# A change to a kernel

A Trainium2 kernel in raw Bass. Each change is traced through the code before it is run; then its result is given, and at the end why.

## The inputs

From the reference program:

~~~python
kernel_name = 'mk_conv_attn_hybrid_d2_conv_nhwc768_r4_fec9df'
~~~

The reference program's inputs, by name, type and shape:

~~~text
x: float32 [4, 16, 16, 192]
L0_conv_gate_w: float32 [8, 192]
L0_conv_fc1_w: float32 [8, 512, 192]
L0_conv_fc1_b: float32 [8, 512]
L0_conv_fc2_w: float32 [8, 192, 512]
L0_conv_fc2_b: float32 [8, 192]
L0_conv_w1_w: float32 [512, 192]
L0_conv_w1_b: float32 [512]
L0_conv_w3_w: float32 [512, 192]
L0_conv_w3_b: float32 [512]
L0_conv_w2_w: float32 [192, 512]
L0_conv_w2_b: float32 [192]
L1_attn_w_qkv: float32 [576, 192]
L1_attn_w_out: float32 [192, 192]
L1_attn_b_out: float32 [192]
L1_ffn_w_gate: float32 [192, 16]
L1_ffn_expert_bias: float32 [16]
L1_ffn_wg: float32 [16, 192, 384]
L1_ffn_wu: float32 [16, 192, 384]
L1_ffn_wd: float32 [16, 384, 192]
L1_ffn_swg: float32 [192, 384]
L1_ffn_swu: float32 [192, 384]
L1_ffn_swd: float32 [384, 192]
~~~

## The kernel

This version passes the check below. Parts that the changes do not touch are left out, as marked.

~~~python
from contextlib import ExitStack
import numpy as np
import concourse.bass as bass
from concourse import mybir
ALU = mybir.AluOpType
ACT = mybir.ActivationFunctionType
AXX = mybir.AxisListType.X
F32 = mybir.dt.float32
F32R = mybir.dt.float32r
I32 = mybir.dt.int32
U32 = mybir.dt.uint32
P = 128
IMAGES, TOKENS_IMG = 4, 256
T = IMAGES * TOKENS_IMG
NT = T // P
C = 192
CH = 96
NCH = C // CH
GROUP = C // 32
HEADS, D = 12, 16
HG = 32
HPC = P // HG
HC = HEADS // HPC
QKC = 2 * HC
# ... lines 25 to 27 left out
NB0 = TOPK * T // P + E0 - 1
NB1 = TOPK * T // P + E1 - 1
OUT_OF_BOUNDS = 4096
C_IDENT = 0
# ... lines 32 to 34 left out
C_MASK = C_IOTA + P
C_TOK1 = C_MASK + TOKENS_IMG
C_BLK = C_TOK1 + NT
C_SUBT = C_BLK + NB1 + 1
C_SUM = C_SUBT + NT * E1
C_LOW = C_SUM + HPC
C_ALL = C_LOW + 1
def constants():
# ... lines 43 to 49 left out
    k = np.arange(TOKENS_IMG)
    c[:, C_MASK:C_MASK + TOKENS_IMG] = np.where(n[:, None] % 64 == k[None, :] % 64, 0.5, 1.0)
# ... lines 52 to 55 left out
    c[:, C_SUM:C_SUM + HPC] = n[:, None] == n[None, 0:HPC] * HG + D
    c[:, C_LOW] = -1.0 * (n % HG >= D)
# ... lines 58 to 60 left out
        self.l, self.E, self.NB, self.I, self.IC, self.hid = n, experts, blocks, inner, inner // P, hid
# ... lines 62 to 98 left out
def build(nc, d, out):
    with ExitStack() as ctx:
        def sb(name, shape, dt=F32):
            return ctx.enter_context(nc.sbuf_tensor(name, shape, dt))
        def sem(name):
            return ctx.enter_context(nc.semaphore(name))
        bank = ctx.enter_context(nc.psum_tensor("bank", [P, 8, 512], F32))
        xn_rows = [nc.dram_tensor(f"xn_rows{l}", [T, C], F32).ap() for l in range(2)]
        sum0 = nc.dram_tensor("sum0", [T, C], F32).ap()
# ... lines 108 to 110 left out
        ident = const[:, C_IDENT:C_IDENT + P]
# ... lines 112 to 114 left out
        mask = const[:, C_MASK:C_MASK + TOKENS_IMG]
        tok1 = const[:, C_TOK1:C_TOK1 + NT]
        blk_start = const[:, C_BLK:C_BLK + NB1 + 1]
        sum_row = const[:, C_SUM:C_SUM + HPC]
        minus_low = const[:, C_LOW:C_LOW + 1]
        ones = sb("ones", [P, P])
        with nc.sbuf_tensor("w_first", [P, E1 * NCH * 2 * I1], F32) as w_first:
# ... lines 122 to 129 left out
        hid0 = w_first[:, o:o + (I0 // P) * T].rearrange("p (i t) -> p i t", t=T)
        o += (I0 // P) * T
        x_t = w_first[0:CH, o:o + NCH * T].rearrange("p (k t) -> p k t", t=T)
        o += NCH * T
# ... lines 134 to 137 left out
        a -= NT * HEADS * HG
        v_tok = w_first[:, a:a + NT * HEADS * HG].rearrange("p (j h d) -> p j h d", j=NT, h=HEADS)
# ... lines 140 to 142 left out
        a -= HC * C
        wo = w_first[:, a:a + HC * C].rearrange("p (k c) -> p k c", k=HC)
        a -= HC * TOKENS_IMG
        o_t = w_first[:, a:a + HC * TOKENS_IMG].rearrange("p (k t) -> p k t", k=HC)
        a -= 2 * TOKENS_IMG
        o_raw = w_first[:, a:a + 2 * TOKENS_IMG].rearrange("p (k t) -> p k t", k=2)
        behind = a_end - a
        a -= 3 * HC * T
        sb("before_attention", [P, a])
        q_parts = sb("q_parts", [P, HC, T], F32R)
        k_high = sb("k_high", [P, HC, T], F32R)
        k_low = sb("k_low", [P, HC, T], F32R)
# ... lines 155 to 158 left out
        def w_parts(k, c, m):
            o = NCH * QKC * P + k * C if c is None else (k * QKC + c) * P
# ... lines 161 to 165 left out
        MIDDLE = (a + 3 * HC * T) // per_expert
        comb_t = w_second[0:E0 + 1, E0 * (I0 // P) * C:E0 * (I0 // P) * C + T]
        with nc.sbuf_tensor("scratch", [P, 4096], F32) as scratch:
            pass
        with nc.sbuf_tensor("xn_high", [P, NCH, T], F32R) as xn_high:
            with nc.sbuf_tensor("xn_low", [P, NCH, T], F32R) as xn_low:
# ... lines 172 to 175 left out
        def scratch_at(o, *dims):
            n = int(np.prod(dims))
            ap = scratch[:, o:o + n]
            return ap.rearrange("p (a b) -> p a b", a=dims[0]) if len(dims) == 2 else ap.rearrange(
                "p (a b c) -> p a b c", a=dims[0], b=dims[1])
        x_tok = sb("x_tok", [P, NT, C])
        xn_tok = sb("xn_tok", [P, NT, C])
# ... lines 183 to 189 stand in the diff
        chan_dev = sb("chan_dev", [CH, NCH * IMAGES])
        grp_rstd = sb("grp_rstd", [CH, NCH * IMAGES])
        tok_stats = sb("tok_stats", [P, NT, 6])
        tok_mv = sb("tok_mv", [P, NT, 2])
        tok_rstd = sb("tok_rstd", [P, NT])
# ... lines 195 to 210 left out
        before = sb("before", [P, NT + 1, E1])
# ... lines 212 to 225 left out
        slot_tok = sb("slot_tok", [P, NB1 + 1], I32)
        slot_w = sb("slot_w", [P, NB1 + 1])
        rows = [sb(f"rows{i}", [P, C]) for i in range(2)]
        rows_t = sb("rows_t", [CH + 1, NCH, P])
        act_h = sb("act_h", [P, I0])
# ... lines 231 to 247 stand in the diff
            "out_w_loaded", "gate1_loaded", "shared1_loaded", "gate_up_loaded", "down_loaded"))
        s_x = [sem(f"x_loaded_chunk{k}") for k in range(NCH)]
        s_qkvw, w_high_ready, w_low_ready, xn_low_ready = (
            sem("qkv_w_loaded"), sem("qkv_w_high_ready"), sem("qkv_w_low_ready"), sem("xn_low_ready"))
# ... lines 252 to 265 left out
        for l, (E, NB, I) in enumerate(((E0, NB0, I0), (E1, NB1, I1))):
# ... lines 267 to 270 left out
        sc_ps, nmax_ready, e1_ready, att_ready = (
            sem("scores_in_psum"), sem("neg_max_ready"), sem("exp_ready"), sem("att_ready"))
        att_t_ps, p2_ready, av_ps = sem("att_t_in_psum"), sem("p2_ready"), sem("av_in_psum")
        o_raw_ready, sums_ps, inv_ready, wide_ready, spread_ps = (
            sem("o_raw_ready"), sem("sums_in_psum"), sem("inverse_sums_ready"), sem("inverse_sums_repeated"),
# ... lines 276 to 281 stand in the diff
                n[0] += 1
                ins.then_inc(s, 1)
            def join():
                eng.wait_ge(s, n[0])
            def go(ins):
                step(ins)
# ... lines 288 to 304 stand in the diff
        plan = {
            0: ([0, ("shared", 1, 0), ("shared", 2, 1), "rows", 3, "count", 4, "rank", 5, "expert", 6, 7, "slots",
                 "comb"],
                [0, 1, "top2", 2, "pads", 3, "ended", 4, "blocks", 5, "places", "expert", 6, "slots", "comb", 7]),
# ... lines 309 to 315 left out
        def bc(ap, axis, shape):
            return ap.unsqueeze(axis).to_broadcast(shape)
        block = ctx.enter_context(nc.Block())
        @block.sync
        def _(sp):
            for k in range(NCH):
                sp.dma_start(x_t[:, k], d["x_t"][:, k]).then_inc(s_x[k], 16)
            sp.dma_start(const[:, 0:C_TRI], d["const"][:, 0:C_TRI]).then_inc(s_const, 16)
            sp.dma_start(gate_w[0][:], d["gate0"]).then_inc(s_gate0, 16)
            sp.dma_start(w13, d["w13"]).then_inc(s_w13, 16)
            sp.dma_start(b13[:], d["b13"]).then_inc(s_w13, 16)
            sp.dma_start(const[:, C_TRI:], d["const"][:, C_TRI:]).then_inc(s_tables, 16)
            sp.dma_start(w2, d["w2"]).then_inc(s_sh0, 16)
            sp.dma_start(b2[0:E0, :], d["fc2_b"]).then_inc(s_sh0, 16)
            sp.dma_start(b2[E0:E0 + 1, :], d["w2_b"]).then_inc(s_sh0, 16)
            sp.dma_start(x_tok[:], by_tile(d["x"])).then_inc(x_tok_in, 16)
            sp.dma_start(fc1[0:CH], d["fc1"]).then_inc(s_fc1, 16)
            sp.dma_start(fc1[CH:CH + 1, :, 1, :], d["fc1_b"]).then_inc(s_fc1, 16)
            sp.dma_start(fc2, d["fc2"]).then_inc(s_fc2, 16)
            sp.wait_ge(tp_out, NT // 2)
            sp.dma_start(by_tile(xn_rows[0]), xn_tok[:]).then_inc(xn_stored, 16)
            sp.dma_start(wqkv[:, 0:NCH * QKC * P], d["wqk"].rearrange("p k c m -> p (k c m)")).then_inc(s_qkvw, 16)
            sp.dma_start(wqkv[:, NCH * QKC * P:], d["wv"].rearrange("p k c -> p (k c)")).then_inc(s_qkvw, 16)
            sp.dma_start(gate_w[1][0:CH], d["gate1"]).then_inc(s_gate1, 16)
            sp.dma_start(gate_w[1][CH:CH + 1, 1, :], d["bias1"]).then_inc(s_gate1, 16)
            sp.dma_start(sh1[:], d["sh1"]).then_inc(s_sh1, 16)
            sp.dma_start(sh1d[:], d["sh1d"]).then_inc(s_sh1, 16)
            for j in range(NT):
                sp.wait_ge(L0.sh_y_ready, j + 1)
                sp.dma_start(sum0[j * P:(j + 1) * P], y_sh[j % 2][:]).then_inc(L0.sh_stored[j % 2], 16)
            sp.wait_ge(L0.added, 16 * NB0)
            for half in range(2):
                t = slice(half * NT // 2, (half + 1) * NT // 2)
                sp.dma_start(x_tok[:, t], by_tile(sum0)[:, t]).then_inc(sum_ready[half], 16)
            sp.wait_ge(L0.y_ps, NB0)
            sp.dma_start(wo, d["wo"]).then_inc(s_attw, 16)
# ... lines 352 to 358 stand in the diff
            sp.dma_start(by_tile(xn_rows[1]), xn_tok[:]).then_inc(xn_stored, 16)
            for e in range(MIDDLE, E1 - 1):
                sp.dma_start(wg_up[:, e], d["gate_up"][:, e]).then_inc(s_w1a, 16)
            for j in range(NT):
                if j == NT // 2:
                    sp.dma_start(wg_up[:, E1 - 1], d["gate_up"][:, E1 - 1]).then_inc(s_w1a, 16)
                sp.wait_ge(L1.sh_y_ready, j + 1)
                sp.dma_start(out[j * P:(j + 1) * P], y_sh[j % 2][:]).then_inc(L1.sh_stored[j % 2], 16)
            sp.wait_ge(L1.added, 16 * NB1)
        def pool_blocks(pool, L, target):
            pool.wait_ge(L.slots_ready, 1)
            pool.wait_ge(xn_stored, 16 * (L.l + 1))
            def gather(b):
                pool.indirect_dma_start(
                    rows[b % 2][:], None, xn_rows[L.l],
                    bass.IndirectOffsetOnAxis(slot_tok[:, b:b + 1].bitcast(U32), 0),
                    bounds_check=T - 1, oob_is_err=False).then_inc(L.rows_in[b % 2], 16)
            def add(b):
# ... lines 377 to 379 left out
                pool.indirect_dma_start(
                    target, bass.IndirectOffsetOnAxis(slot_tok[:, b:b + 1].bitcast(U32), 0), y[b % 2][:], None,
                    bounds_check=T - 1, oob_is_err=False, compute_op=ALU.add).then_inc(L.added, 16)
# ... lines 383 to 395 left out
        def _(pool):
            fills = [(ones[:], 1.0), (rows[0][:], 0.0), (rows[1][:], 0.0), (comb[:, :, E0:E0 + 1], 1.0),
                     (xn_t[CH:CH + 1, 1, :], 1.0), (rows_t[CH:CH + 1, 1, :], 1.0),
                     (v_tok[:, :, :, D:HG], 0.0), (v_tok[:, :, :, D:D + 1], 1.0),
                     (before[:, 0, :], 0.0)]
            for n, (ap, v) in enumerate(fills):
                nc.gpsimd.memset(ap, v).then_inc(pool_c, 1)
# ... lines 403 to 415 stand in the diff
        def act_norm_transposes(act, which, pairs):
            for n in pairs:
                act.wait_ge(tp_ps, which * (NT // 2) + n + 1)
                src = bank[:, tp_bank(which, n), :]
                if which == 0:
                    ins = nc.scalar.copy(xn_tok[:, 2 * n:2 * n + 2, :],
                                         src[:, 0:2 * C].rearrange("p (j c) -> p j c", c=C))
                else:
                    ins = nc.scalar.copy((xn_high if which == 1 else xn_t)[0:CH, :, 2 * n * P:(2 * n + 2) * P],
                                         src[0:CH].rearrange("p (k t) -> p k t", k=NCH))
# ... lines 426 to 430 left out
        def act_shared(act, L, s):
# ... lines 432 to 435 left out
            if L.l == 0:
                ins = nc.scalar.activation(g_sh[s % 2][:], bank[:, 4 + s % 2, :], ACT.Gelu,
                                           bias=b13[:, 0, ic:ic + 1])
            else:
                ins = nc.scalar.activation(g_sh[s % 2][:], bank[:, 4 + s % 2, :], ACT.Silu)
# ... lines 441 to 463 left out
        def _(act):
            act.wait_ge(var_ready, 1)
            nc.scalar.sqrt(grp_rstd[:], grp_rstd[:]).then_inc(std_ready, 1)
            for s in range(2 * L0.IC):
                act_shared(act, L0, s)
                if s == 2:
                    act_norm_transposes(act, 0, range(NT // 2))
                    act.wait_ge(L0.gap_ready, 1)
                    nc.scalar.activation(gap_e[:], gap[:], ACT.Exp).then_inc(L0.gap_exp, 1)
# ... lines 473 to 478 left out
            for n in range(2 * QKC):
# ... lines 480 to 483 left out
                if c < HC:
                    if n >= 2:
                        act.wait_ge(parts_ready, n - 1)
                    ins = nc.scalar.copy(q_high[n % 2][:].bitcast(F32R), bank[:, n % 6, :])
                else:
# ... lines 489 to 521 stand in the diff
            act_shared(act, L1, 0)
            act_norm_transposes(act, 2, (2, 3))
            for s in range(1, 2 * L1.IC):
                act_shared(act, L1, s)
                if s == 1:
                    act.wait_ge(L1.gap_ready, 1)
                    nc.scalar.activation(gap_e[:], gap[:], ACT.Exp).then_inc(L1.gap_exp, 1)
            act_blocks(act, L1)
        @block.vector
        def _(dve):
            v = nc.vector
            step, join, go = chained(dve, dve_c)
            for k in range(NCH):
                dve.wait_ge(s_x[k], 16)
                for img in range(IMAGES):
                    step(v.bn_stats(chan_stats[:, k * IMAGES + img, :],
                                    x_t[:, k, img * TOKENS_IMG:(img + 1) * TOKENS_IMG]))
            join()
            for n in range(NCH * IMAGES):
                v.bn_aggr(chan_mv[:, n, :], chan_stats[:, n, :]).then_inc(chan_ready, 1)
            dve.wait_ge(gmean_ps, 1)
            go(v.tensor_copy(grp_mean[:], bank[0:CH, 0, 0:NCH * IMAGES]))
            go(v.tensor_tensor(chan_dev[:], chan_mv[:, :, 0], grp_mean[:], ALU.subtract))
            go(v.tensor_tensor(chan_dev[:], chan_dev[:], chan_dev[:], ALU.mult))
            v.tensor_tensor(chan_dev[:], chan_dev[:], chan_mv[:, :, 1], ALU.add).then_inc(dev_ready, 1)
            dve.wait_ge(gvar_ps, 1)
            v.tensor_scalar(grp_rstd[:], bank[0:CH, 0, 64:64 + NCH * IMAGES], 1e-5, None, ALU.add
                            ).then_inc(var_ready, 1)
            dve.wait_ge(std_ready, 1)
            go(v.reciprocal(grp_rstd[:], grp_rstd[:]))
            for img in range(IMAGES):
                for k in range(NCH):
                    n = k * IMAGES + img
                    span = slice(img * TOKENS_IMG, (img + 1) * TOKENS_IMG)
                    v.tensor_scalar(xn_t[0:CH, k, span], x_t[:, k, span], grp_mean[:, n:n + 1],
                                    grp_rstd[:, n:n + 1], ALU.subtract, ALU.mult).then_inc(xn_t_ready, 1)
            def route(L, stage):
                E, NBP = L.E, L.NB + 1
                if stage == "top2":
                    dve.wait_ge(L.logits_ps, 2)
                    lg = logit[:, :, 0:E]
                    go(v.tensor_copy(lg, bank[:, 3, 0:NT * E].rearrange("p (j e) -> p j e", e=E)))
# ... lines 564 to 570 left out
                    go(v.tensor_copy(choice[:], top8i[:, :, 0:TOPK]))
                    dve.wait_ge(s_tables, 16)
                    iota_e = bc(iota[:, 0:E], 1, [P, NT, E])
                    for k in range(TOPK):
                        step(v.tensor_tensor(picked[:, k, :, 0:E], iota_e,
                                             bc(choice[:, :, k], 2, [P, NT, E]), ALU.is_equal))
                    join()
                    go(v.tensor_tensor(at_pick[:, :, 0:E], picked[:, 0, :, 0:E], picked[:, 1, :, 0:E], ALU.add))
                    dve.wait_ge(filled, 1)
                    for j in range(NT):
                        ins = v.tensor_tensor(before[:, j + 1, 0:E], before[:, j, 0:E], at_pick[:, j, 0:E], ALU.add)
                        if j < NT - 1:
                            go(ins)
                    ins.then_inc(L.prefix_ready, 1)
                    dve.wait_ge(L.gap_exp, 1)
                    go(v.tensor_scalar(gap_1[:], gap_e[:], 1.0, None, ALU.add))
                    go(v.reciprocal(weight[:, 0, :], gap_1[:]))
                    go(v.tensor_tensor(weight[:, 1, :], gap_e[:], weight[:, 0, :], ALU.mult))
                    if L.l == 0:
                        w = [bc(weight[:, k, :], 2, [P, NT, E]) for k in range(TOPK)]
                        go(v.tensor_tensor(comb_a[:], picked[:, 0, :, 0:E], w[0], ALU.mult))
                        go(v.tensor_tensor(comb[:, :, 0:E], picked[:, 1, :, 0:E], w[1], ALU.mult))
                        v.tensor_tensor(comb[:, :, 0:E], comb[:, :, 0:E], comb_a[:], ALU.add
                                        ).then_inc(L.comb_ready, 1)
                elif stage == "pads":
                    dve.wait_ge(L.count_ps, 1)
                    go(v.tensor_scalar(count_i[0:E], bank[0:E, 3, 256:257], float(P - 1), None, ALU.add))
                    go(v.tensor_scalar(count_i2[0:E], count_i[0:E], 7, 7, ALU.arith_shift_right,
                                       ALU.arith_shift_left))
                    go(v.tensor_copy(padded[0:E], count_i2[0:E]))
                    v.tensor_scalar(padded_b[0:E], ones[0:E, :], padded[0:E, 0:1], None, ALU.mult
                                    ).then_inc(L.pads_ready, 1)
                elif stage == "ended":
                    dve.wait_ge(L.rank_ps, 1)
                    go(v.tensor_copy(padded[0:E], bank[0:E, 3, 260:261]))
# ... lines 606 to 608 left out
                    for k in range(TOPK):
                        go(v.tensor_tensor(at_pick[:, :, 0:E], picked[:, k, :, 0:E], rank, ALU.mult))
                        go(v.tensor_reduce(slot[:, k, :], at_pick[:, :, 0:E], AXX, ALU.add))
                    go(v.tensor_copy(slot_i[:], slot[:].rearrange("p k j -> p (k j)")))
# ... lines 613 to 615 left out
                    go(v.tensor_copy(slot_f[:], slot_j[:]))
                elif stage == "expert":
                    dve.wait_ge(L.expert_ps, 1)
                    for g, size in enumerate(L.sizes):
                        v.tensor_scalar(blk_weights[:, g, 0:NBP], bank[0:1, 3, 264:264 + NBP], float(E - 1),
                                        float(size), ALU.min, ALU.mult).then_inc(L.expert_ready, 1)
                elif stage == "blocks":
                    n = TOPK * NT
                    go(v.tensor_tensor(eq_blk[:, :, 0:NBP], bc(iota[:, 0:NBP], 1, [P, n, NBP]),
                                       bc(slot_f[:, 1, :], 2, [P, n, NBP]), ALU.is_equal))
                    go(v.tensor_copy(weight_high[:].bitcast(F32R), weight[:]))
                    go(v.tensor_tensor(weight_low[:], weight[:], weight_high[:], ALU.subtract))
                    for k in range(TOPK):
                        s = slice(k * NT, (k + 1) * NT)
                        for part, value in enumerate((tok1, weight_high[:, k, :], weight_low[:, k, :])):
                            v.tensor_tensor(in_blk[:, s, part, 0:NBP], eq_blk[:, s, 0:NBP],
                                            bc(value, 2, [P, NT, NBP]), ALU.mult).then_inc(L.in_blk_ready, 1)
                elif stage == "places":
# ... lines 634 to 637 left out
                elif stage == "slots":
                    dve.wait_ge(L.slots_ps, 1)
                    sm = bank[:, 6, 0:3 * NBP].rearrange("p (w b) -> p w b", w=3)
                    go(v.tensor_scalar(empty[:, 0:NBP], sm[:, 0], 0.0, float(OUT_OF_BOUNDS), ALU.is_equal, ALU.mult))
                    go(v.tensor_copy(slot_w[:, 0:NBP], sm[:, 1]))
# ... lines 643 to 646 left out
                    dve.sem_inc(L.slots_ready, 1)
                elif stage == "comb":
# ... lines 649 to 652 left out
            def shared(L, s):
# ... lines 654 to 659 left out
                dst = L.hid[half][:, ic, :]
                if L.l == 0:
                    ins = v.scalar_tensor_tensor(dst, bank[:, 1 + s % 2, :], b13[:, 1, ic:ic + 1],
                                                 g_sh[s % 2][:], ALU.add, ALU.mult)
                else:
                    ins = v.tensor_tensor(dst, bank[:, 1 + s % 2, :], g_sh[s % 2][:], ALU.mult)
# ... lines 666 to 685 left out
            def product(L, b):
                dve.wait_ge(L.up_ps, b + 1)
                dve.wait_ge(L.gate_act, b + 1)
                v.tensor_tensor(act_h[:, 0:I1], bank[:, 6, 0:I1], act_g[:], ALU.mult).then_inc(L.hid_ready, 1)
            def result(L, b, u, first=False):
# ... lines 691 to 693 left out
                v.tensor_scalar(y[u][:], bank[:, 1, 0:C], slot_w[:, bass.ds(b, 1)], None, ALU.mult
# ... lines 695 to 715 left out
            def ln_stats(half):
                tiles = range(half * NT // 2, (half + 1) * NT // 2)
                for j in tiles:
                    step(v.bn_stats(tok_stats[:, j, :], x_tok[:, j, :]))
                join()
                for j in tiles:
                    step(v.bn_aggr(tok_mv[:, j, :], tok_stats[:, j, :]))
                join()
                t = slice(tiles[0], tiles[-1] + 1)
                v.tensor_scalar(tok_rstd[:, t], tok_mv[:, t, 1], 1e-5, None, ALU.add).then_inc(var_ready, 1)
            def ln_rows(which, half):
                tiles = range(half * NT // 2, (half + 1) * NT // 2)
                t = slice(tiles[0], tiles[-1] + 1)
                dve.wait_ge(std_ready, 2 * which + half)
                go(v.reciprocal(tok_rstd[:, t], tok_rstd[:, t]))
                for j in tiles:
                    v.tensor_scalar(xn_tok[:, j, :], x_tok[:, j, :], tok_mv[:, j, 0:1], tok_rstd[:, j:j + 1],
                                    ALU.subtract, ALU.mult).then_inc(xn_tok_ready, 1)
            def stage(L, s):
                if isinstance(s, int):
                    shared(L, s)
                elif s[0] == "y":
# ... lines 738 to 744 left out
            for half in range(2):
                dve.wait_ge(sum_ready[half], 16)
                ln_stats(half)
                ln_rows(1, half)
# ... lines 749 to 755 left out
            for n in range(2 * QKC):
# ... lines 757 to 761 left out
                if c < HC:
                    ins = v.scalar_tensor_tensor(q_parts[:, c, span], q_high[n % 2][:], minus_low,
                                                 bank[:, n % 6, :], ALU.mult, ALU.add)
                else:
# ... lines 766 to 774 stand in the diff
            dve.wait_ge(filled, 1)
            for n in range(NT // 2):
                dve.wait_ge(v_ps, n + 1)
# ... lines 778 to 792 stand in the diff
                dve.wait_ge(sums_ps, c + 1)
# ... lines 794 to 826 stand in the diff
            shared(L1, 1)
            for s in plan[1][1]:
                stage(L1, s)
            blocks(L1)
        @block.tensor
        def _(pe):
            def tile(j):
                return slice(j * P, (j + 1) * P)
            def route(L, stage):
                E, NBP = L.E, L.NB + 1
# ... lines 837 to 840 left out
                elif stage == "rank":
# ... lines 842 to 844 left out
                    dst = bank[:, 7, 0:NT * E].rearrange("p (j e) -> p j e", e=E)
                    subt = const[0:E, C_SUBT:C_SUBT + NT * E1].rearrange("p (j e) -> p j e", e=E1)[:, :, 0:E]
                    pe.matmul(dst, tri, at_pick[:, :, 0:E], start=True, stop=False)
                    pe.matmul(dst, ones[:], before[:, 0:NT, 0:E], start=False, stop=False)
                    pe.matmul(dst, padded_b[0:E, :], subt, start=False, stop=True)
                    pe.matmul(bank[0:E, 3, 260:261], subt[:, 0, :], padded[0:E, :], start=True, stop=False)
                    pe.matmul(bank[0:E, 3, 260:261], ident[0:E, 0:E], padded[0:E, :], start=False, stop=True
                              ).then_inc(L.rank_ps, 1)
                elif stage == "expert":
# ... lines 854 to 856 left out
                elif stage == "slots":
# ... lines 858 to 862 left out
                    dst = bank[:, 6, 0:3 * NBP].rearrange("p (w b) -> p w b", w=3)
                    for m in range(n):
                        ins = pe.matmul(dst, at_place[:, m, :], in_blk[:, m, :, 0:NBP],
                                        start=(m == 0), stop=(m == n - 1))
                    ins.then_inc(L.slots_ps, 1)
                elif stage == "comb":
                    pe.wait_ge(L.comb_ready, 1)
                    for half in range(2):
                        for j in range(NT // 2):
                            ins = pe.transpose(bank[0:E0 + 1, 7 * half, tile(j)],
                                               comb[:, half * NT // 2 + j, :], ident)
                        ins.then_inc(L.comb_ps, 1)
            def logits(L, j):
                rows_k = CH + 1 if L.l else CH
                for k in range(NCH):
                    kr = rows_k if k == 1 else CH
                    ins = pe.matmul(bank[:, 3, j * L.E:(j + 1) * L.E], xn_t[0:kr, k, tile(j)],
# ... lines 880 to 882 left out
            def shared(L, s, gate_half=None):
                if gate_half is not None:
# ... lines 885 to 887 left out
                for g, (bk, done) in enumerate(((4, L.sh_a_ps), (1, L.sh_c_ps))):
                    if s >= 2:
                        pe.wait_ge(L.sh_g_ready if g == 0 else L.sh_h_ready, s - 1)
                    for k in range(NCH):
                        ins = pe.matmul(bank[:, bk + s % 2, :], w[:, k, g, ic * P:(ic + 1) * P],
                                        xn_t[0:CH, k, half * HALF:(half + 1) * HALF],
                                        start=(k == 0), stop=(k == NCH - 1))
                    ins.then_inc(done, 1)
                    if gate_half is not None:
# ... lines 897 to 901 left out
            def out_tile(L, j):
# ... lines 903 to 911 left out
                dst = bank[:, out_bank(L, j), 0:C]
                if L.l == 0:
                    pe.wait_ge(L.comb_out, 2)
                    pe.matmul(dst, comb_t[:, tile(j)], b2[:], start=True, stop=False)
                for ic in range(L.IC):
                    ins = pe.matmul(dst, L.hid[half][:, ic, tile(j % (NT // 2))], w[:, ic, :],
                                    start=(L.l == 1 and ic == 0), stop=(ic == L.IC - 1))
                ins.then_inc(L.sh_y_ps, 1)
            def rows_transpose(L, b, u, n):
                pe.wait_ge(L.rows_in[u], (n + 1) * 16)
                for k in range(NCH):
                    ins = pe.transpose(bank[0:CH, 0, tile(k)], rows[u][:, k * CH:(k + 1) * CH], ident)
                ins.then_inc(L.rows_t_ps, 1)
            def weights(L, b, g):
                tensor, size = (w_first, w_second)[g], L.sizes[g]
                start = pe.value_load(blk_weights[0:1, g, bass.ds(b, 1)], min_val=0, max_val=(L.E - 1) * size)
                def part(rows, o, n):
                    return tensor[0:rows, o:o + (L.E - 1) * size + n][:, bass.ds(start, n)]
                return part
# ... lines 931 to 944 left out
            def hid_transpose(L, b):
                pe.wait_ge(L.hid_ready, b + 1)
                for ic in range(L.IC):
                    ins = pe.transpose(bank[:, 7, tile(ic)], act_h[:, tile(ic)], ident)
# ... lines 949 to 991 left out
            pe.wait_ge(chan_ready, NCH * IMAGES)
            pe.matmul(bank[0:CH, 0, 0:NCH * IMAGES], gavg, chan_mv[:, :, 0], start=True, stop=True
                      ).then_inc(gmean_ps, 1)
            pe.wait_ge(dev_ready, 1)
            pe.matmul(bank[0:CH, 0, 64:64 + NCH * IMAGES], gavg, chan_dev[:], start=True, stop=True
                      ).then_inc(gvar_ps, 1)
            pe.wait_ge(filled, 1)
            def stage(L, s):
                if isinstance(s, int):
                    shared(L, s)
                elif s[0] == "y":
                    out_tile(L, s[1])
                elif s[0] == "shared":
                    shared(L, s[1], s[2])
                elif s == "rows":
                    for n in range(NT // 2):
                        if n >= 2:
                            pe.wait_ge(tp_out, n - 1)
                        for m in range(2):
                            for k in range(NCH):
                                ins = pe.transpose(bank[:, tp_bank(0, n), (m * NCH + k) * CH:(m * NCH + k + 1) * CH],
                                                   xn_t[0:CH, k, tile(2 * n + m)], ident[0:CH, 0:CH])
# ... lines 1014 to 1016 left out
            pe.wait_ge(xn_t_ready, NCH * IMAGES)
# ... lines 1018 to 1024 left out
            def norm_transposes(which, half):
                for n in (2 * half, 2 * half + 1):
                    pe.wait_ge(xn_tok_ready, (which - 1) * NT + 2 * (n + 1))
                    for k in range(NCH):
                        for m in range(2):
                            ins = pe.transpose(bank[0:CH, tp_bank(which, n), (k * 2 + m) * P:(k * 2 + m + 1) * P],
                                               xn_tok[:, 2 * n + m, k * CH:(k + 1) * CH], ident)
# ... lines 1032 to 1035 left out
            for n in range(2 * QKC):
# ... lines 1037 to 1040 left out
                if n >= 6:
                    pe.wait_ge(parts_ready, n - 5)
                for k in range(NCH):
                    w, x = w_parts(k, c, P), [a[0:CH, k, half * HALF:(half + 1) * HALF] for a in (xn_high, xn_low)]
                    for g, h in PASSES:
# ... lines 1046 to 1055 stand in the diff
                        for m in pair:
                            h = m % HEADS
                            r = slice(HG * (h % HPC), HG * (h % HPC + 1))
# ... lines 1059 to 1068 stand in the diff
                for m in range(2):
                    for k in range(NCH):
                        w, x = w_parts(k, None, C), [a[0:CH, k, tile(2 * n + m)] for a in (xn_high, xn_low)]
                        for g, h in PASSES:
                            ins = pe.matmul(bank[:, 6 + n % 2, m * C:(m + 1) * C], x[h], w[g],
                                            start=(k == 0 and (g, h) == PASSES[0]),
# ... lines 1075 to 1121 stand in the diff
                if img == 0:
                    pe.wait_ge(s_attw, 16)
                for qt in range(2):
                    for k in range(HC):
# ... lines 1126 to 1145 stand in the diff
            shared(L1, 0, 0)
            pe.wait_ge(x_new, IMAGES)
            norm_transposes(2, 1)
            pe.wait_ge(tp_out, NT // 2 * 3)
            shared(L1, 1, 1)
# ... lines 1151 to 1154 left out
def kernel(**inputs):
# ... lines 1156 to 1160 left out
    x = a["x"].reshape(T, C)
    qkv = a["L1_attn_w_qkv"].reshape(3, HEADS, D, C)
    qk = np.stack([qkv[0:2], qkv[0:2]], 2)
    wo = np.zeros((HC, HPC, HG, C), np.float32)
    wo[:, :, 0:D] = a["L1_attn_w_out"].T.reshape(HC, HPC, D, C)
    wo[0, 0, D] = a["L1_attn_b_out"]
    arrays = {
        "x": x,
        "x_t": chunks(x.T),
        "const": constants(),
        "gate0": chunks(a["L0_conv_gate_w"].T),
        "w13": np.stack([chunks(a["L0_conv_w1_w"].T), chunks(a["L0_conv_w3_w"].T)], 2),
        "b13": np.stack([a["L0_conv_w1_b"].reshape(-1, P).T, a["L0_conv_w3_b"].reshape(-1, P).T], 1),
        "w2": a["L0_conv_w2_w"].T.reshape(I0 // P, P, C).transpose(1, 0, 2),
# ... lines 1175 to 1180 left out
        "wqk": chunks(qk.reshape(-1, C).T).reshape(CH, NCH, QKC, P),
        "wv": chunks(a["L1_attn_w_qkv"][2 * C:].T),
        "wo": wo.reshape(HC, P, C).transpose(1, 0, 2),
# ... lines 1184 to 1195 left out
    out = nc.dram_tensor("out_0", (T, C), F32, kind="ExternalOutput").ap()
# ... lines 1197 to 1199 left out
~~~

## The check

Each version is built for the chip and then run in the instruction-level simulator with its race detector on. The run must end, and the outputs must be finite and agree with the reference within bounds. A version can fail by a data race, a semaphore race, a deadlock, NaN or inf, wrong values, a read of memory that it has not written, or a refusal by the build. The simulator fills memory that was never written with NaN and refuses most reads of bytes that still belong to an earlier tile. The race detector takes semaphore waits and drains, with what follows from them, as order. Queue order serves between TensorE's matmuls and transposes, except in the row-tile case below; on another engine it does not order a compute instruction's write after an earlier compute instruction's read, whatever the distance. It also counts as data races, when nothing orders them, two engines on one PSUM bank and 32-partition quadrant, reads included; two matmuls from different row tiles of one tiling mode into one bank and quadrant; and two Pool instructions in which different Q7 cores both read or both write the same 16 partitions, the cores being counted from each operand's start partition. A wait on an engine's compute instruction covers its earlier compute instructions. Most reads of SBUF or PSUM bytes last written under another tensor's name are refused, padding included.

## Change 1, to the kernel above

~~~diff
--- before.py
+++ after.py
@@ -183,7 +183,8 @@
         hid1 = [w_first[:, (E1 - 1) * per_expert:], xn_tok[:].rearrange("p j c -> p (j c)")]
         hid1 = [h.rearrange("p (i t) -> p i t", t=T // 2) for h in hid1]
         hid0 = [hid0[:, :, 0:T // 2], hid0[:, :, T // 2:T]]
-        xn_t = sb("xn_t", [CH + 1, NCH, T])
+        xn_t_room = sb("xn_t", [P, NCH, T])
+        xn_t = xn_t_room[0:CH + 1]
         chan_stats = sb("chan_stats", [CH, NCH * IMAGES, 6])
         chan_mv = sb("chan_mv", [CH, NCH * IMAGES, 2])
         grp_mean = sb("grp_mean", [CH, NCH * IMAGES])
@@ -231,17 +232,19 @@
         act_g = sb("act_g", [P, I1])
         hid_t = sb("hid_t", [P, I0])
         y = [sb(f"y{i}", [P, C]) for i in range(2)]
-        g_sh = [sb(f"g_sh{i}", [P, 512]) for i in range(2)]
+        g_room = sb("g_sh", [P, 2, 512])
+        g_sh = [g_room[:, i] for i in range(2)]
         y_sh = [sb(f"y_sh{i}", [P, C]) for i in range(2)]
-        neg_max = sb("neg_max", [P, 4, 2])
-        exp_sum = sb("exp_sum", [P, 4, 2])
-        exp_inv = sb("exp_inv", [P, 2, 2])
+        neg_max = sb("neg_max", [P, 4, 4])
+        exp_sum = sb("exp_sum", [P, 4, 4])
+        exp_inv = sb("exp_inv", [P, 2, 4])
         o_inv = sb("o_inv", [P, 2, HPC])
         o_inv_wide = act_h[:, 0:2 * P].rearrange("p (a g d) -> p a g d", a=2, g=HPC)
         q_high = [act_h, hid_t]
-        e1 = [scratch_at(512 * i, 2, TOKENS_IMG) for i in range(3)]
-        att = [scratch_at(512 * (3 + i), 2, TOKENS_IMG) for i in range(2)]
-        p2_t = [scratch_at(512 * (5 + i), 2, TOKENS_IMG) for i in range(3)]
+        e1 = [scratch_at(1024 * i, 4, TOKENS_IMG) for i in range(3)]
+        p2_t = [scratch_at(3072, 4, TOKENS_IMG),
+                xn_t_room[:, 0, :].rearrange("p (a b) -> p a b", a=4),
+                g_room[:].rearrange("p a (b c) -> p (a b) c", b=2)]
         s_const, s_gate0, s_sh0, s_fc1, s_fc2 = (sem(n) for n in (
             "const_loaded", "gate0_loaded", "shared0_loaded", "fc1_loaded", "fc2_loaded"))
         s_attw, s_gate1, s_sh1, s_w1a, s_w1b = (sem(n) for n in (
@@ -276,6 +279,7 @@
             sem("inverse_sums_in_psum"))
         o_ready, proj_ps, x_new = sem("o_ready"), sem("proj_in_psum"), sem("x_updated")
         out_done = sem("out_stored")
+        exp_inv_ready, pool_half, att2_ready = sem("exp_inv_ready"), sem("second_head_scaled"), sem("second_head_ready")
         def chained(eng, s):
             n = [0]
             def step(ins):
@@ -288,17 +292,15 @@
                 join()
             return step, join, go
         N_HEADS = IMAGES * HEADS
-        SUMS = 7
-        TAIL = 3
-        ATT_STEPS = N_HEADS + SUMS + 3 - TAIL
-        def chunk_at(n, lag):
-            last = N_HEADS // HPC - 1
-            if lag >= SUMS and n == N_HEADS - 1 + lag - TAIL:
-                return last
-            c = (n - lag + 1) // HPC - 1
-            return c if (n - lag + 1) % HPC == 0 and 0 <= c < last + (lag < SUMS) else None
-        def sums_bank(c):
-            return 0 if c == N_HEADS // HPC - 1 else 7
+        N_PAIRS = N_HEADS // 2
+        N_CHUNKS = N_HEADS // HPC
+        PAIRS_CHUNK = HPC // 2
+        def chunk_at(p, lag):
+            c = (p - lag + 1) // PAIRS_CHUNK - 1
+            if c == N_CHUNKS - 1 or (p - lag + 1) % PAIRS_CHUNK or c < 0 or c >= N_CHUNKS:
+                return None
+            return c
+        SUMS_AT = TOKENS_IMG
         HALF = T // 2
         PASSES = ((0, 0), (1, 0), (0, 1))
         later = [("y", j) for j in range(NT // 2, NT)]
@@ -352,7 +354,7 @@
             for e in range(EARLY):
                 sp.dma_start(wg_up[:, e], d["gate_up"][:, e]).then_inc(s_w1a, 16)
             sp.dma_start(w_second[:], d["down"]).then_inc(s_w1b, 16)
-            sp.wait_ge(sc_ps, N_HEADS)
+            sp.wait_ge(sc_ps, N_PAIRS)
             for e in range(EARLY, MIDDLE):
                 sp.dma_start(wg_up[:, e], d["gate_up"][:, e]).then_inc(s_w1a, 16)
             sp.wait_ge(xn_tok_ready, 2 * NT)
@@ -403,13 +405,26 @@
                 pool.wait_ge(pool_c, n + 1)
             pool.sem_inc(filled, 1)
             pool_blocks(pool, L0, sum0)
-            for c in range(N_HEADS // HPC):
+            def widen(c):
                 pool.wait_ge(inv_ready, c + 1)
                 if c:
                     pool.wait_ge(spread_ps, c)
                 nc.gpsimd.tensor_copy(o_inv_wide.rearrange("p a g d -> p (a g) d"),
                                       bc(o_inv[:].rearrange("p a g -> p (a g)"), 2, [P, 2 * HPC, HG])
                                       ).then_inc(wide_ready, 1)
+            def second_head(p):
+                pool.wait_ge(exp_inv_ready, p + 1)
+                for q in (2, 3):
+                    nc.gpsimd.tensor_scalar(e1[p % 3][:, q, :], e1[p % 3][:, q, :], exp_inv[:, p % 2, q:q + 1], None,
+                                            ALU.mult).then_inc(pool_half, 1)
+                pool.wait_ge(pool_half, 2 * (p + 1))
+                nc.gpsimd.tensor_tensor(e1[p % 3][:, 2:4, :], e1[p % 3][:, 2:4, :], bc(mask, 1, [P, 2, TOKENS_IMG]),
+                                        ALU.mult).then_inc(att2_ready, 1)
+            for p in range(N_PAIRS):
+                second_head(p)
+                if chunk_at(p, 2) is not None:
+                    widen(chunk_at(p, 2))
+            widen(N_CHUNKS - 1)
             pool_blocks(pool, L1, out)
         def tp_bank(which, n):
             return 6 + n % 2 if which == 0 else (1, 2, 6, 7)[n] if which == 1 else (1, 2, 0, 7)[n]
@@ -489,33 +504,36 @@
                     ins = nc.scalar.mul(k_high[:, c - HC, half * HALF:(half + 1) * HALF], bank[:, n % 6, :],
                                         D ** -0.5)
                 ins.then_inc(high_ready, 1)
-            def exp_scores(n):
-                act.wait_ge(nmax_ready, n + 1)
-                if n >= 3:
-                    act.wait_ge(att_ready, n - 2)
-                for qt in range(2):
-                    nc.scalar.activation(e1[n % 3][:, qt, :], bank[:, n % 4, qt * 256:(qt + 1) * 256], ACT.Exp,
-                                         bias=neg_max[:, n % 4, qt:qt + 1],
-                                         accum_out=exp_sum[:, n % 4, qt:qt + 1]).then_inc(e1_ready, 1)
-            def exp_att(n):
-                act.wait_ge(att_t_ps, n + 1)
-                if n >= 3:
-                    act.wait_ge(av_ps, n - 2)
-                nc.scalar.activation(p2_t[n % 3][:].rearrange("p a b -> p (a b)"), bank[:, 4 + n % 2, :],
-                                     ACT.Exp).then_inc(p2_ready, 1)
+            def exp_scores(p):
+                act.wait_ge(nmax_ready, p + 1)
+                if p >= 3:
+                    act.wait_ge(att_t_ps, p - 2)
+                for q in range(4):
+                    ins = nc.scalar.activation(e1[p % 3][:, q, :], bank[:, 2 * (p % 2) + q // 2, (q % 2) * 256:(q % 2 + 1) * 256],
+                                               ACT.Exp, bias=neg_max[:, p % 4, q:q + 1],
+                                               accum_out=exp_sum[:, p % 4, q:q + 1])
+                ins.then_inc(e1_ready, 1)
+            def exp_att(p):
+                act.wait_ge(att_t_ps, p + 1)
+                if p >= 3:
+                    act.wait_ge(av_ps, (p - 3) // PAIRS_CHUNK + 1)
+                nc.scalar.activation(p2_t[p % 3].rearrange("p a b -> p (a b)"),
+                                     bank[:, 4:6, :].rearrange("p a b -> p (a b)"), ACT.Exp).then_inc(p2_ready, 1)
             def out_copy(c):
-                act.wait_ge(av_ps, HPC * (c + 1))
+                act.wait_ge(av_ps, c + 1)
                 if c >= 2:
                     act.wait_ge(o_ready, c - 1)
                 nc.scalar.copy(o_raw[:, c % 2, :], bank[:, 6, 0:TOKENS_IMG]).then_inc(o_raw_ready, 1)
             act.wait_ge(v_ps, NT // 2)
-            for n in range(N_HEADS + 3):
-                if n < N_HEADS:
-                    exp_scores(n)
-                if 0 <= n - 2 < N_HEADS:
-                    exp_att(n - 2)
-                if chunk_at(n, 3) is not None:
-                    out_copy(chunk_at(n, 3))
+            exp_scores(0)
+            exp_scores(1)
+            for p in range(N_PAIRS):
+                if p + 2 < N_PAIRS:
+                    exp_scores(p + 2)
+                exp_att(p)
+                if chunk_at(p, 1) is not None:
+                    out_copy(chunk_at(p, 1))
+            out_copy(N_CHUNKS - 1)
             act_std(act, 2, 0)
             act_norm_transposes(act, 2, (0, 1))
             act_std(act, 2, 1)
@@ -766,9 +784,10 @@
                     ins = v.scalar_tensor_tensor(k_low[:, c - HC, span], bank[:, n % 6, :], D ** -0.5,
                                                  k_high[:, c - HC, span].bitcast(F32), ALU.mult, ALU.subtract)
                 ins.then_inc(parts_ready, 1)
-            def neg_maximum(n):
-                dve.wait_ge(sc_ps, n + 1)
-                v.tensor_reduce(neg_max[:, n % 4, :], bank[:, n % 4, :].rearrange("p (a b) -> p a b", a=2),
+            def neg_maximum(p):
+                dve.wait_ge(sc_ps, p + 1)
+                b = 2 * (p % 2)
+                v.tensor_reduce(neg_max[:, p % 4, :], bank[:, b:b + 2, :].rearrange("p b (a k) -> p (b a) k", a=2),
                                 AXX, ALU.max, negate=True).then_inc(nmax_ready, 1)
             neg_maximum(0)
             neg_maximum(1)
@@ -778,15 +797,16 @@
                 v.tensor_copy(v_tok[:, 2 * n:2 * n + 2, :, 0:D].rearrange("p j h d -> p (j h) d"),
                               bank[:, 6 + n % 2, 0:2 * C].rearrange("p (m d) -> p m d", d=D)
                               ).then_inc(v_out, 1)
-            def attention(n):
-                dve.wait_ge(e1_ready, 2 * n + 2)
-                if n >= 2:
-                    dve.wait_ge(att_t_ps, n - 1)
-                go(v.reciprocal(exp_inv[:, n % 2, :], exp_sum[:, n % 4, :]))
-                for qt in range(2):
-                    ins = v.scalar_tensor_tensor(att[n % 2][:, qt, :], e1[n % 3][:, qt, :], exp_inv[:, n % 2, qt:qt + 1],
+            def attention(p):
+                dve.wait_ge(e1_ready, p + 1)
+                if p >= 2:
+                    dve.wait_ge(att2_ready, p - 1)
+                go(v.reciprocal(exp_inv[:, p % 2, :], exp_sum[:, p % 4, :]))
+                dve.sem_inc(exp_inv_ready, 1)
+                for q in range(2):
+                    ins = v.scalar_tensor_tensor(e1[p % 3][:, q, :], e1[p % 3][:, q, :], exp_inv[:, p % 2, q:q + 1],
                                                  mask, ALU.mult, ALU.mult)
-                    if qt == 0:
+                    if q == 0:
                         step(ins)
                 ins.then_inc(att_ready, 1)
             def invert_sums(c):
@@ -794,33 +814,34 @@
                 if c:
                     dve.wait_ge(wide_ready, c)
                 v.reciprocal(o_inv[:].rearrange("p a h -> p (a h)"),
-                             bank[:, sums_bank(c), 0:2 * HPC]).then_inc(inv_ready, 1)
+                             bank[:, 6, SUMS_AT:SUMS_AT + 2 * HPC]).then_inc(inv_ready, 1)
             def out_norm(c):
                 dve.wait_ge(spread_ps, c + 1)
                 if c >= HC:
                     dve.wait_ge(proj_ps, c // HC)
-                v.tensor_tensor(o_t[:, c % HC, :], o_raw[:, c % 2, :], bank[:, sums_bank(c), 0:TOKENS_IMG], ALU.mult
+                v.tensor_tensor(o_t[:, c % HC, :], o_raw[:, c % 2, :], bank[:, 7, 0:TOKENS_IMG], ALU.mult
                                 ).then_inc(o_ready, 1)
             def residual(img):
                 dve.wait_ge(proj_ps, img + 1)
                 go(v.tensor_tensor(x_tok[:, 2 * img:2 * img + 2, :], x_tok[:, 2 * img:2 * img + 2, :],
                                    bank[:, 7, 0:2 * C].rearrange("p (j c) -> p j c", c=C), ALU.add))
                 dve.sem_inc(x_new, 1)
-            for n in range(ATT_STEPS):
-                if 2 <= n < N_HEADS:
-                    neg_maximum(n)
-                if 0 <= n - 1 < N_HEADS:
-                    attention(n - 1)
-                if n == N_HEADS:
-                    ln_stats(0)
-                if chunk_at(n, SUMS) is not None:
-                    invert_sums(chunk_at(n, SUMS))
-                if n == ATT_STEPS - 1:
-                    ln_rows(2, 0)
-                if chunk_at(n, SUMS + 2) is not None:
-                    out_norm(chunk_at(n, SUMS + 2))
-                if (chunk_at(n, SUMS + 3) or 0) % HC == HC - 1:
-                    residual(chunk_at(n, SUMS + 3) // HC)
+            for p in range(N_PAIRS):
+                if p + 2 < N_PAIRS:
+                    neg_maximum(p + 2)
+                attention(p)
+                if chunk_at(p, 2) is not None:
+                    invert_sums(chunk_at(p, 2))
+                if chunk_at(p, 3) is not None:
+                    out_norm(chunk_at(p, 3))
+                if (chunk_at(p, 4) or 0) % HC == HC - 1:
+                    residual(chunk_at(p, 4) // HC)
+            ln_stats(0)
+            out_norm(N_CHUNKS - 2)
+            invert_sums(N_CHUNKS - 1)
+            ln_rows(2, 0)
+            out_norm(N_CHUNKS - 1)
+            residual(IMAGES - 1)
             ln_stats(1)
             ln_rows(2, 1)
             shared(L1, 0)
@@ -1046,10 +1067,10 @@
                         ins = pe.matmul(bank[:, n % 6, :], w[g], x[h], start=(k == 0 and (g, h) == PASSES[0]),
                                         stop=(k == NCH - 1 and (g, h) == PASSES[-1]))
                 ins.then_inc(qk_ps, 1)
-            def scores(n):
-                pair, img = (n, n + 1), n // HEADS
-                if n >= 4:
-                    pe.wait_ge(e1_ready, 2 * (n - 2))
+            def scores(p):
+                pair, img = (2 * p, 2 * p + 1), 2 * p // HEADS
+                if p >= 2:
+                    pe.wait_ge(e1_ready, p - 1)
                 for qt in range(2):
                     q0 = img * TOKENS_IMG + qt * P
                     for part in (k_high, k_low):
@@ -1059,10 +1080,10 @@
                             ins = pe.matmul(bank[:, m % 4, qt * 256:(qt + 1) * 256], q_parts[r, h // HPC, q0:q0 + P],
                                             part[r, h // HPC, img * TOKENS_IMG:(img + 1) * TOKENS_IMG],
                                             start=(part is k_high), stop=(part is k_low))
-                            if qt == 1 and part is k_low:
-                                ins.then_inc(sc_ps, 1)
+                ins.then_inc(sc_ps, 1)
             pe.wait_ge(parts_ready, 2 * QKC)
             scores(0)
+            scores(1)
             for n in range(NT // 2):
                 if n >= 2:
                     pe.wait_ge(v_out, n - 1)
@@ -1075,47 +1096,45 @@
                                             stop=(k == NCH - 1 and (g, h) == PASSES[-1]))
                 ins.then_inc(v_ps, 1)
             pe.wait_ge(v_out, NT // 2)
-            def att_transpose(n):
-                pe.wait_ge(att_ready, n + 1)
-                if n >= 2:
-                    pe.wait_ge(p2_ready, n - 1)
+            def att_transpose(p):
+                for m in range(2):
+                    pe.wait_ge((att_ready, att2_ready)[m], p + 1)
+                    if p and m == 0:
+                        pe.wait_ge(p2_ready, p)
+                    for kt in range(2):
+                        for qt in range(2):
+                            ins = pe.transpose(bank[:, 4 + m, (kt * 2 + qt) * P:(kt * 2 + qt + 1) * P],
+                                               e1[p % 3][:, 2 * m + qt, tile(kt)], ident)
+                ins.then_inc(att_t_ps, 1)
+            def weigh_values(c):
+                pe.wait_ge(p2_ready, PAIRS_CHUNK * (c + 1))
+                if c:
+                    pe.wait_ge(o_raw_ready, c)
+                img = c // HC
                 for kt in range(2):
-                    for qt in range(2):
-                        dst = bank[:, 4 + n % 2, (kt * 2 + qt) * P:(kt * 2 + qt + 1) * P]
-                        src = att[n % 2][:, qt, tile(kt)]
-                        if kt == qt:
-                            ins = pe.matmul(dst, src, ident, start=True, stop=True)
-                        else:
-                            ins = pe.transpose(dst, src, ident)
-                ins.then_inc(att_t_ps, 1)
-            def weigh_values(n):
-                img, h = n // HEADS, n % HEADS
-                g, c = n % HPC, n // HPC
-                pe.wait_ge(p2_ready, n + 1)
-                if g == 0 and c:
-                    pe.wait_ge(o_raw_ready, c)
-                for kt in range(2):
-                    ins = pe.matmul(bank[g * HG:(g + 1) * HG, 6, 0:TOKENS_IMG],
-                                    v_tok[:, 2 * img + kt, h, :], p2_t[n % 3][:, kt, :],
-                                    start=(kt == 0), stop=(kt == 1))
+                    for g in range(HPC):
+                        p = c * PAIRS_CHUNK + g // 2
+                        ins = pe.matmul(bank[g * HG:(g + 1) * HG, 6, 0:TOKENS_IMG],
+                                        v_tok[:, 2 * img + kt, (c % HC) * HPC + g, :], p2_t[p % 3][:, 2 * (g % 2) + kt, :],
+                                        start=(kt == 0), stop=(kt == 1))
                 ins.then_inc(av_ps, 1)
             def sums_by_token(c):
                 pe.wait_ge(o_raw_ready, c + 1)
-                if sums_bank(c) == 0:
-                    pe.wait_ge(e1_ready, 2 * N_HEADS)
-                elif c and c % HC == 0:
+                if c:
+                    pe.wait_ge(inv_ready, c)
+                for qt in range(2):
+                    o = SUMS_AT + qt * HPC
+                    ins = pe.matmul(bank[:, 6, o:o + HPC], o_raw[:, c % 2, tile(qt)], sum_row,
+                                    start=True, stop=True)
+                ins.then_inc(sums_ps, 1)
+            def spread_inverses(c):
+                pe.wait_ge(wide_ready, c + 1)
+                if c and c % HC == 0:
                     pe.wait_ge(x_new, c // HC)
                 elif c:
                     pe.wait_ge(o_ready, c)
                 for qt in range(2):
-                    o = qt * HPC
-                    ins = pe.matmul(bank[:, sums_bank(c), o:o + HPC], o_raw[:, c % 2, tile(qt)], sum_row,
-                                    start=True, stop=True)
-                ins.then_inc(sums_ps, 1)
-            def spread_inverses(c):
-                pe.wait_ge(wide_ready, c + 1)
-                for qt in range(2):
-                    ins = pe.transpose(bank[:, sums_bank(c), tile(qt)], o_inv_wide[:, qt].rearrange("p g d -> p (g d)"), ident)
+                    ins = pe.transpose(bank[:, 7, tile(qt)], o_inv_wide[:, qt].rearrange("p g d -> p (g d)"), ident)
                 ins.then_inc(spread_ps, 1)
             def project(img):
                 pe.wait_ge(o_ready, HC * (img + 1))
@@ -1126,20 +1145,23 @@
                         ins = pe.matmul(bank[:, 7, qt * C:(qt + 1) * C], o_t[:, k, tile(qt)], wo[:, k, :],
                                         start=(k == 0), stop=(k == HC - 1))
                 ins.then_inc(proj_ps, 1)
-            for n in range(ATT_STEPS):
-                if n % 2 and n + 1 < N_HEADS:
-                    scores(n + 1)
-                if 0 <= n - 2 < N_HEADS:
-                    att_transpose(n - 2)
-                if 0 <= n - 3 < N_HEADS:
-                    weigh_values(n - 3)
-                if chunk_at(n, SUMS) is not None:
-                    sums_by_token(chunk_at(n, SUMS))
-                if chunk_at(n, SUMS + 2) is not None:
-                    spread_inverses(chunk_at(n, SUMS + 2))
-                if (chunk_at(n, SUMS + 3) or 0) % HC == HC - 1:
-                    project(chunk_at(n, SUMS + 3) // HC)
-            pe.wait_ge(p2_ready, N_HEADS)
+            for p in range(N_PAIRS):
+                if p + 2 < N_PAIRS:
+                    scores(p + 2)
+                att_transpose(p)
+                if chunk_at(p, 1) is not None:
+                    weigh_values(chunk_at(p, 1))
+                if chunk_at(p, 2) is not None:
+                    sums_by_token(chunk_at(p, 2))
+                if chunk_at(p, 3) is not None:
+                    spread_inverses(chunk_at(p, 3))
+                if (chunk_at(p, 4) or 0) % HC == HC - 1:
+                    project(chunk_at(p, 4) // HC)
+            weigh_values(N_CHUNKS - 1)
+            spread_inverses(N_CHUNKS - 2)
+            sums_by_token(N_CHUNKS - 1)
+            spread_inverses(N_CHUNKS - 1)
+            project(IMAGES - 1)
             norm_transposes(2, 0)
             pe.wait_ge(tp_out, NT + 2)
             pe.wait_ge(s_sh1, 32)
~~~

### Trace

1. Hunks in order.
- `xn_t` becomes a slice of `xn_t_room` [128, 2, 1024].
- `g_sh` becomes views of `g_room`. `neg_max`, `exp_sum` and `exp_inv` widen to 4 columns. `e1` has 3 slots of [4, 256] in `scratch`. `att` goes. `p2_t` lies in `scratch` at 3072, `xn_t_room[:, 0, :]` and `g_room`.
- New semaphores: `exp_inv_ready`, `pool_half`, `att2_ready`.
- N_PAIRS = 24, N_CHUNKS = 12, PAIRS_CHUNK = 2, new `chunk_at`, SUMS_AT = 256.
- SP waits `sc_ps >= 24`.
- Pool gains `widen` and `second_head`.
- ScalarE: `exp_scores` and `exp_att` by pair, `out_copy` by chunk; banks 0-3, 4:6, 6.
- VectorE: `neg_maximum` over two banks; `attention` in place on `e1`; sums read from bank 6, column 256; `out_norm` from bank 7; new loop and tail.
- TensorE: `scores(p)` increments once; `att_transpose` fills banks 4 and 5; `weigh_values` works per chunk; sums go into bank 6; new loop and tail.

2. Space and shapes. `scratch` use is 3·1024 + 1024 = 4096 columns, exactly its width. `xn_t_room` has the same bytes per partition as before, and `g_room` equals the two old tensors. The statistics grow by a few words. Both aliased `p2_t` slots hold 1024 columns, written by `exp_att` under their own tensor's name before `weigh_values` reads them. The ones row `xn_t[CH:CH + 1, 1, :]` is chunk 1, while `p2_t[1]` overwrites chunk 0 only, so it survives.

3. `chunk_at(p, lag)` gives c = (p − lag + 1)//2 − 1 when p − lag + 1 is even. Chunk c therefore falls at p = 2c + 1 + lag.
- lag 1: p = 2, 4, …, 22, c = 0..10.
- lag 2: p = 3, …, 23, c = 0..10.
- lag 3: p = 4, …, 22, c = 0..9.
- lag 4: p = 5, …, 23, c = 0..9; projections for c = 2, 5, 8 at p = 9, 15, 21.
The tails add 11 for lags 1 and 2, then 10 and 11 for lag 3, then image 3. Every chunk is covered once.

4. Score banks. `scores(p)` writes `m % 4`: banks 0,1 for even p and 2,3 for odd p, matching `2 * (p % 2) + q // 2`. The two heads are different row tiles and go to different banks. `scores(p)` waits `e1_ready >= p − 1`, which is `exp_scores(p − 2)`, and that waited for `neg_maximum(p − 2)`. VectorE's read precedes ScalarE's through `nmax_ready`. Both readers are done before the rewrite.

5. Deadlock on the first trips? TensorE runs scores 0, 1, the values, `scores(2)` (needs `e1_ready >= 1`), then `att_transpose(0)`. ScalarE runs `exp_scores` 0, 1, 2, then `exp_att(0)`. VectorE runs `neg_maximum(2)` (needs `sc_ps >= 3`), then `attention(0)`. At p = 1, `exp_scores(3)` waits `att_t_ps >= 1`, given at p = 0. `att_transpose(1)` waits `p2_ready >= 1`, from `exp_att(0)`. No cycle forms.

6. Slots of `e1`, `exp_sum` and `exp_inv`. `exp_scores(p)` waits for `att_transpose(p − 3)`, which waited `att_ready` and `att2_ready` of that pair. `attention(p)` rewrites `exp_inv[:, p % 2]` after `att2_ready >= p − 1`, so Pool has finished reading it. VectorE's own reads in `attention(p − 2)` at q = 0 are joined by the next `go`; q = 1 precedes the reciprocal of p − 1, whose wait covers earlier instructions. Pool's operands all start at partition 0, and `pool.wait_ge(pool_half, 2 * (p + 1))` orders its read after its writes.

7. Slots of `p2_t`. `exp_att(3)` overwrites slot 0 and waits `av_ps >= 1` (chunk 0, pairs 0 and 1). `exp_att(4)` overwrites slot 1 (pair 1) and waits `1//2 + 1 = 1`. `exp_att(5)` overwrites pair 2 (chunk 1) and waits 2; `weigh_values(1)` is issued at p = 4. The last, p = 23, waits 11, chunk 10 with pair 20. This closes.

8. Bank 6 now has three users: `weigh_values` (TensorE write), `out_copy` (ScalarE read) and, newly, `invert_sums`:
`v.reciprocal(o_inv..., bank[:, 6, SUMS_AT:SUMS_AT + 2 * HPC]).then_inc(inv_ready, 1)`.
TensorE's order is `weigh_values(0)` at p = 2, `sums_by_token(0)` at p = 3, `weigh_values(1)` at p = 4, and `spread_inverses(0)` after it in the same trip. VectorE runs `invert_sums(0)` at p = 3, after `attention(3)`. Is `invert_sums(0)` ordered before `weigh_values(1)`, which writes `bank[g * HG:(g + 1) * HG, 6, 0:TOKENS_IMG]` on all four quadrants?

9. What TensorE has waited for by then:
- `weigh_values(1)` waits `p2_ready >= 4` and `o_raw_ready >= 1`, both ScalarE. `exp_att(3)` follows `exp_scores(5)`, which waited `neg_maximum(5)`, issued before `invert_sums(0)`.
- `scores(6)` waits `e1_ready >= 5`, which is `exp_scores(4)`, earlier still.
- `att_transpose(4)` precedes it in trip 4 and waits `att_ready >= 5`. `attention(4)` is issued on VectorE after `invert_sums(0)`, and a wait on an engine's compute instruction covers its earlier compute instructions.
So the read is ordered before the write. In general `invert_sums(c)` at p = 2c + 3 precedes `attention(2c + 4)`, and `weigh_values(c + 1)` follows `att_transpose(2c + 4)`. Closed for c = 0..9.

10. The last trip breaks that pattern. `invert_sums(10)` runs at p = 23, after `attention(23)`, the last one. TensorE at p = 23 runs `att_transpose(23)` and `sums_by_token(10)`; `chunk_at(23, 3)` is None, and `chunk_at(23, 4)` = 9 gives 9 % 3 = 0, so no projection. Next comes the tail's `weigh_values(11)`.
- It waits `p2_ready >= 24`: `exp_att(23)` waited only `att_t_ps >= 24` and `av_ps >= 11`.
- It waits `o_raw_ready >= 11`: `out_copy(10)` at p = 22 waited `av_ps >= 11` and `o_ready >= 9`, which is `out_norm(8)` at p = 20.
- `att_ready >= 24` and `att2_ready >= 24` reach VectorE only up to `attention(23)`. `widen(10)` comes after `second_head(23)` on Pool.
- `sums_by_token(10)` waited `inv_ready >= 10`, which is `invert_sums(9)`.
The first TensorE wait behind `invert_sums(10)` is `wide_ready >= 11` in `spread_inverses(10)`, one call after `weigh_values(11)`. So VectorE's read of bank 6, columns 256:264, is unordered with TensorE's writes to columns 0:256 of the same quadrants. The Trainium skill, "PSUM — Partial Sum Buffer", states that two engines on one bank and quadrant collide even at disjoint columns.

11. Remaining places. ScalarE against VectorE on bank 6: `out_copy(c)` precedes `sums_by_token(c)`, and `out_copy(c + 1)` follows `weigh_values(c + 1)`, so only c = 10 inherits the gap. On bank 7, `spread_inverses(c)` waits `o_ready >= c` or `x_new`, and `project` waits `o_ready`. The removed `pe.wait_ge(p2_ready, N_HEADS)` is replaced by the wait for 24 in `weigh_values(11)`. The four `start=True` matmuls of `weigh_values` in bank 6 write separate quadrants. `exp_att` reads 1024 fp32 over two banks, under ScalarE's 4K PSUM free size. The body of `chained` is partly left out, as are `act_std` and the later waits on `g_sh`.

12. Weighing. The printed lines show no deadlock, count mismatch or unwritten read. The one fault found is structural: no wait lies between `invert_sums(10)` and `weigh_values(11)` on bank 6, on any schedule. A build refusal of Pool's pointer-scalar instruction or the two-bank operands would come earlier, but nothing printed indicates one. The forecast is a data race, a PSUM bank conflict at the end of the attention loop.

Verdict before the run: it fails with a data race (chance of passing: 10 in 100).

### Result

The version failed with a data race.

~~~text
PsumBankConflict: PSUM bank conflict (core 0): PE WRITE(bank) and the earlier DVE READ(bank) both use PSUM bank 6, partitions 0-31, and nothing orders them: the earlier instruction is DVE instruction #347 and engine PE is only synchronized with DVE instructions through #346.
Prior Instruction I-1860 : DVE Reciprocal wait:S[inverse_sums_repeated]>=10 out=[dt.float32@o_inv_set:[[8, 128], [1, 8]]] in=[dt.float32@bank_set+3328:[[4096, 128], [1, 8]]]  update:S[inverse_sums_ready]++1
Current Instruction I-3565 :  PE Matmult wait:S[o_raw_ready]>=11 out=[dt.float32@bank_set+3072:[[4096, 32], [1, 256]]] in=[dt.float32@xn_t_set:[[2048, 128], [1, 256]], dt.float32@w_first_set+22144:[[24576, 128], [1, 32]]] start_tensor_calc=True stop_tensor_calc=False tile_size=(128, 32) tile_position=(0, 0) 
~~~

## Trying a fix

Step 10 found this fault. The Reciprocal, DVE #347, waits `inverse_sums_repeated` >= 10 and is `invert_sums(10)`; element 3328 is bank 6, column 256. The Matmult waits `o_raw_ready` >= 11 and opens `weigh_values(11)` at 3072; PE knows DVE through #346. The repair needs an `inv_ready` wait before that write.

~~~diff
--- before.py
+++ after.py
@@ -1111,4 +1111,5 @@
                 if c:
                     pe.wait_ge(o_raw_ready, c)
+                    pe.wait_ge(inv_ready, c)
                 img = c // HC
                 for kt in range(2):
~~~

`weigh_values(c)` now follows `invert_sums(c - 1)`, for `c` = 11 as well. The new risk is a deadlock. TensorE issues `sums_by_token(c - 1)` one trip earlier, and `invert_sums(c - 1)` otherwise needs only `widen(c - 2)`, whose inputs are earlier still, so no cycle forms. The later wait in `sums_by_token` repeats a count already reached. A second fault in the tail or in left-out users of the shared rooms remains possible, but the printed waits order them. Chance of passing: 87 in 100.

The patched version passed the check.

The run confirms that the bank 6 conflict is gone and nothing else shows; the patched version was not run on a chip. It cures the fault. For `c` = 1 to 10 the new wait repeats existing order; for 11 it gives up the overlap with `invert_sums(10)`. "The repair needs an `inv_ready` wait" is too narrow: `wide_ready` >= 11, raised by `widen(10)` behind `invert_sums(10)`, would also order the write. "otherwise needs only `widen(c - 2)`" omits `attention(2c + 1)`, ahead on VectorE. "the printed waits order them" guesses at left-out users.

## Why change 1 failed

The rule is in the message and in the Trainium skill, "PSUM — Partial Sum Buffer": two engines on one bank and 32-partition quadrant must be ordered, even at disjoint columns. Before the change the sums lay in bank 7 or 0, so `invert_sums` never read the bank that `weigh_values` writes.

A chip would be harmed whenever the two accesses overlap in time (not run): that page reports `PSUM_COLLISION`, status 1004, and mostly wrong data for the reader.

The trace in hindsight. Step 10 decided it, after step 9 showed why c = 0..9 are covered. Step 8's "three users" is false: `sums_by_token` also writes bank 6, making four; the finding is unaffected. Step 11's inherited gap, `out_copy(11)` against `invert_sums(10)`, is real, and the patched version closes it through the same new wait, by way of `av_ps`. Step 12's doubts are settled: the build accepted Pool's pointer-scalar instruction and the two-bank operands. Step 11's "The body of `chained` is partly left out" is false: the kernel's lines and the diff's context together print all of it, so step 6's "joined by the next `go`" rests on printed code.

To carry over. When a change moves a reader into a PSUM bank and 32-partition quadrant that another engine writes, find the wait, direct or through another engine, that orders each read before the next write, whatever the columns. If the order comes only from a wait belonging to the next loop trip, check the last trip and the tail, where that wait no longer occurs.
